# A change to a kernel

A Trainium2 kernel in raw Bass. Each change is traced through the code before it is run; then its result is given, and at the end why.

## The inputs

The reference program's inputs, by name, type and shape:

~~~text
x: float32 [8, 512, 1024]
cond_2048: float32 [8, 1024]
L0_cond_Wq: float32 [16, 512, 32]
L0_cond_Wk: float32 [16, 512, 32]
L0_cond_Wv: float32 [16, 512, 32]
L0_cond_Wo: float32 [512, 512]
L1_cond_coupling: float32 [1024, 1024]
L1_cond_bias: float32 [1024]
~~~

## The kernel

This version passes the check below. Parts that the changes do not touch are left out, as marked.

~~~python
import concourse.bass as bass
from concourse import mybir
from contextlib import ExitStack
F32 = mybir.dt.float32
F16 = mybir.dt.float16
I32 = mybir.dt.int32
ALU = mybir.AluOpType
ACT = mybir.ActivationFunctionType
AX = mybir.AxisListType
P = 128
B = 8
T = 512
N = 1024
NC = N // P
KT = T // P
DK = 32
VROW = 2 * DK
COLS = NC * B
BANK = 512
NBANK = 8
HALVES = N // BANK
TILES = BANK // P
MASKED = -1e30
DT, EPS, ALPHA, BETA, CLAMP = 0.01, 0.08, 0.7, 0.8, 20.0
SHIFT = ALPHA / BETA
STAGES = 4
STEPS = T
RISE = DT / 2 * EPS
STEP = [DT / 2, DT / 2, DT, DT / 6]
THIRD = 5592405 / 2 ** 24
# ... lines 31 to 33 left out
P_SUM = [(k == 0) + 2 * G1[k] + 2 * G2[k] + G3[k] for k in range(3)]
Q_SUM = [-DT * RISE * G2[0], 1 - DT * RISE * G2[1], 2 - DT * RISE * G2[2]]
CHUNKS = [(0, 3), (3, 8)]
NCH = len(CHUNKS)
ORDER = [(0, 0), (0, 1), (1, 0), (1, 1)]
PARTS = 2
SQ = 32
STRIPS = P // SQ
ROWS = PARTS * B
PE_STAGES = 2
UNROLLED = 2
TANH_SCALE = 4096.0
COUP_EXP = 14
DRIVE_LOADS = 8
MATRICES = 4
FILLED = MATRICES + 8
STORE_STEPS = 32
def build(nc, x, x_pt, cond, cond_p, wq, wk, wv, wo, coupling_t, bias_p, out_pt):
    ctx = ExitStack()
    with ctx:
        def sb(name, shape, dt=F32):
            return ctx.enter_context(nc.sbuf_tensor(name, shape, dt))
        def sem(name):
            return ctx.enter_context(nc.semaphore(name))
        drive = sb("drive", [P, T + 2, COLS])
        steps = drive[:, 1:1 + T, :]
        drive_cols = drive[:, :, :].rearrange("p t c -> p (t c)")
        coup = sb("coup", [P, NC, PARTS, STRIPS, NC, SQ], F16)
        tanh_parts = sb("tanh_parts", [P, 2, NC, ROWS], F16)
        turned_sums = sb("turned_sums", [P, NC, SQ])
        xb = sb("xb", [P, KT, N])
        w_qkv = sb("w_qkv", [P, KT, 3 * DK])
        q_aug = sb("q_aug", [P, N])
        k_aug = sb("k_aug", [P, N])
        head_t = sb("head_t", [P, BANK])
        wo_sum = sb("wo_sum", [P, T])
# ... lines 70 to 84 left out
        all_max = sb("all_max", [P, 1])
        top = sb("top", [1, 1])
        power = sb("power", [P, 1])
        inv_power = sb("inv_power", [P, 1])
        coup_scale = sb("coup_scale", [P, 1])
        cond_sb = sb("cond_sb", [P, NC, B])
        bias_sb = sb("bias_sb", [P, NC])
        step_scale = sb("step_scale", [P, STAGES])
        states = iter(range(0, KT * N, COLS))
        def state():
            first = next(states)
            return xb[:, :, :].rearrange("p c n -> p (c n)")[:, first:first + COLS]
        q_st = [state() for s in range(STAGES)]
        q_raw = state()
        half_sum = state()
        tanh_sb = state()
        square = state()
        square0 = state()
        cubic = state()
        base = state()
        z = state()
        z2 = state()
        z3 = state()
        p_st = state()
        p_raw = state()
        bias_b = state()
        drive_b = state()
        drive_p = state()
        g0 = state()
        y = state()
        y_less = state()
        q_share = state()
        rise = [state() for k in (1, 2)]
        q_sum = [state() for k in range(3)]
        p_sum = [state() for k in range(4)]
        z_rest = state()
        ps = ctx.enter_context(nc.psum_tensor("ps", [P, NBANK, BANK], F32))
        score_ps = [ps[:, 0:2, :].rearrange("p a n -> p (a n)"), ps[:, 2:4, :].rearrange("p a n -> p (a n)")]
        turn_ps = [ps[:, 4, :], ps[:, 5, :]]
        head_ps = ps[:, 6, :]
        out_ps = [ps[:, 7, :], ps[:, 6, :]]
        qkv_ps = score_ps[0]
        small_ps = ps[:, 7, :]
        coup_loaded = [sem(f"coup_loaded{c}") for c in range(NC)]
        consts_loaded = sem("consts_loaded")
# ... lines 130 to 145 left out
        setup = sem("setup")
# ... lines 147 to 160 left out
        inv_ready = sem("inv_ready")
        row_scale_ready = sem("row_scale_ready")
        out_done = sem("out_done")
        out_added = sem("out_added")
        product_done = [sem(f"product_done{j}") for j in range(NCH)]
        product_turned = [sem(f"product_turned{j}") for j in range(NCH)]
        half_ready = [sem(f"half_ready{j}") for j in range(NCH)]
        q_next = [sem(f"q_next{j}") for j in range(NCH)]
        tanh_ready = [sem(f"tanh_ready{j}") for j in range(NCH)]
        high_ready = [sem(f"high_ready{j}") for j in range(NCH)]
        parts_ready = [sem(f"parts_ready{j}") for j in range(NCH)]
        square_ready = sem("square_ready")
        cubic_ready = sem("cubic_ready")
        base_ready = sem("base_ready")
        p_ready = sem("p_ready")
        q_share_ready = sem("q_share_ready")
        clipped = sem("clipped")
        square0_ready = sem("square0_ready")
        traced = sem("traced")
        drive_p_ready = sem("drive_p_ready")
        def cols(t, blocks):
            return t[:, B * blocks[0]:B * blocks[1]]
        def by_block(t, blocks):
            return cols(t, blocks).rearrange("p (c b) -> p c b", b=B)
        def product(stage, j):
            w = CHUNKS[j][1] - CHUNKS[j][0]
            return ps[:, NCH * (stage % 2) + j, 0:w * SQ]
        def turned_sum(j, part):
            return turned_sums[:, CHUNKS[j][0]:CHUNKS[j][1], B * part:B * (part + 1)]
        def tanh_part(parity, j, part):
            return tanh_parts[:, parity, CHUNKS[j][0]:CHUNKS[j][1], B * part:B * (part + 1)]
        def coup_stage(c):
            first = T - (NC - c) * N // COLS
            return steps[:, first:first + N // COLS, :].rearrange("p t c -> p (t c)")
        def coup_strip(c, g):
            return coup_stage(c).rearrange("p (c g i) -> p g c i", g=STRIPS, i=SQ)[:, g, :, :]
        def wait_if_any(engine, semaphore, count):
            if not (isinstance(count, int) and count == 0):
                engine.wait_ge(semaphore, count)
        block = ctx.enter_context(nc.Block())
        @block.sync
        def _(sp):
            for i, w in enumerate((wq, wk, wv)):
                sp.dma_start(w_qkv[:, :, DK * i:DK * (i + 1)],
                             w.rearrange("(c p) d -> p c d", p=P)).then_inc(consts_loaded, 16)
            sp.dma_start(cond_sb[:, :, :], cond_p).then_inc(consts_loaded, 16)
            sp.dma_start(bias_sb[:, :], bias_p).then_inc(consts_loaded, 16)
            def load(b):
                wait_if_any(sp, qkv_done, b)
                sp.dma_start(xb[:, :, :], x[bass.ds(b, 1), :, :].rearrange("o (c p) n -> p (o c) n", p=P))\
                  .then_inc(x_loaded, 16)
                wait_if_any(sp, k_ready, b)
                wait_if_any(sp, mask_row_ready, b)
                sp.dma_start(mask_bc[:, :], cond[bass.ds(b, 1), :].broadcast_to([DK + 1, N]))\
                  .then_inc(mask_loaded, 16)
# ... lines 216 to 218 left out
            for i in range(DRIVE_LOADS):
# ... lines 220 to 222 left out
                s = slice(i * T // DRIVE_LOADS, (i + 1) * T // DRIVE_LOADS)
                sp.dma_start(steps[:, s, :], x_pt[:, s, :]).then_inc(drive_loaded, 16)
            with sp.Fori(1, B) as b:
                load(b)
            with sp.Fori(0, T // STORE_STEPS) as i:
                sp.wait_ge(traced, i * STORE_STEPS + (1 + STORE_STEPS))
                sp.dma_start(out_pt[:, bass.ds(i * STORE_STEPS, STORE_STEPS), :],
                             steps[:, bass.ds(i * STORE_STEPS, STORE_STEPS), :]).then_inc(stored, 16)
            sp.wait_ge(stored, 16 * (T // STORE_STEPS))
        @block.gpsimd
        def _(pool):
# ... lines 234 to 237 left out
            nc.gpsimd.affine_select(out=ident[:, :], in_=ident[:, :], compare_op=ALU.not_equal, fill=1.0,
                                    base=0, pattern=[[-1, P]], channel_multiplier=1).then_inc(pool_ready, 1)
            pool.wait_ge(pool_ready, 3)
            nc.gpsimd.affine_select(out=stack[:, :, :], in_=stack[:, :, :], compare_op=ALU.not_equal,
# ... lines 242 to 250 left out
        def _(act):
            act.dma_start(probs[:, :, :].rearrange("p a (c n) -> p (a c) n", n=T),
                          wo.rearrange("(c p) n -> p c n", p=P)).then_inc(wo_loaded, 16)
            def copy_turned(b, t):
                act.wait_ge(turned[1], b * NC + (t + 1))
                q0 = P * (t % TILES)
                if t % TILES == 0:
                    wait_if_any(act, head_done, b * HALVES + t // TILES)
                nc.scalar.activation(probs_t[:, 4:8, q0:q0 + P],
                                     turn_ps[1].rearrange("p (k q) -> p k q", q=P), ACT.Copy)\
                  .then_inc(turned_copied[1], 1)
            def copy_q_v(b):
                act.wait_ge(qkv_done, b + 1)
                nc.scalar.activation(q_aug[0:DK, :], qkv_ps[0:DK, :], ACT.Copy).then_inc(q_ready, 1)
                nc.scalar.activation(v_t[:, :], qkv_ps[2 * DK:3 * DK, :], ACT.Copy).then_inc(v_copied, 1)
            def copy_head(b, half):
                act.wait_ge(head_done, b * HALVES + (half + 1))
                wait_if_any(act, out_done, b * NC + TILES * half)
                nc.scalar.activation(head_t[0:DK, :], head_ps[0:DK, :], ACT.Copy).then_inc(head_ready, 1)
            def attend(b, more):
                for t in range(NC):
                    act.wait_ge(max_ready, b * NC + (t + 1))
                    if t < 2:
                        wait_if_any(act, turned[1], b * NC)
                    else:
                        act.wait_ge(turned[1], b * NC + (t - 1))
                    nc.scalar.activation(probs[:, t % 2, :], score_ps[t % 2], ACT.Exp,
                                         bias=neg_max[:, t:t + 1],
                                         accum_out=row_sum[:, t:t + 1]).then_inc(probs_ready, 1)
                    if t == TILES + 1:
                        copy_head(b, 0)
                    if t >= 1:
                        copy_turned(b, t - 1)
                if more:
                    copy_q_v(b + 1)
                copy_turned(b, NC - 1)
                copy_head(b, 1)
            act.wait_ge(pool_ready, FILLED)
            copy_q_v(0)
            act.wait_ge(scale_ready, 1)
            for c in range(NC):
                for g in range(STRIPS):
                    last = nc.scalar.activation(coup[:, c, 0, g, :, :], coup_strip(c, g), ACT.Copy,
                                                scale=coup_scale[:, 0:1])
                last.then_inc(coup_high, 1)
            attend(0, True)
            with act.Fori(1, B - 1) as b:
                attend(b, True)
            attend(B - 1, False)
            def tanh(q, j, count):
                act.wait_ge(q_next[j], count)
                nc.scalar.activation(cols(tanh_sb, CHUNKS[j]), cols(q, CHUNKS[j]), ACT.Tanh)\
                  .then_inc(tanh_ready[j], 1)
            def split_high(parity, j, count):
                act.wait_ge(tanh_ready[j], count)
                nc.scalar.activation(tanh_part(parity, j, 0), by_block(tanh_sb, CHUNKS[j]), ACT.Copy,
                                     scale=TANH_SCALE).then_inc(high_ready[j], 1)
            for j in range(NCH):
                tanh(q_st[0], j, 1)
                split_high(0, j, 1)
            with act.Fori(1, 1 + STAGES * STEPS, STAGES * UNROLLED) as now:
                for u in range(STAGES * UNROLLED):
                    s, parity = u % STAGES, (u + 1) % 2
                    made = act.snap(now + 1)
                    q = q_st[s + 1] if s + 1 < STAGES else q_raw
                    for j in range(NCH):
                        tanh(q, j, made)
                        split_high(parity, j, made)
                    if s + 1 < STAGES:
                        nc.scalar.activation(square[:, :], q_st[s + 1][:, :], ACT.Square)\
                          .then_inc(square_ready, 2 if s == 0 else 1)
                    if s == 0:
                        nc.scalar.activation(q_share[:, :], q_st[0][:, :], ACT.Copy, scale=1 - THIRD)\
                          .then_inc(q_share_ready, STAGES)
                    now = made
        @block.tensor
        def _(pe):
            pe.wait_ge(stack_ready, 1)
            pe.wait_ge(wo_loaded, 16)
            wo_rows = probs[:, :, :].rearrange("p a (c n) -> p (a c) n", n=T)
            for c in range(KT):
                last = nc.tensor.matmul(head_ps[0:DK, :], stack_sum[:, :], wo_rows[:, c, :],
                                        start=(c == 0), stop=(c == KT - 1))
            last.then_inc(wo_summed, 1)
            def scores(b, t):
                if t == 1:
                    wait_if_any(pe, probs_ready, b * NC)
                if t >= 2:
                    pe.wait_ge(probs_ready, b * NC + (t - 1))
                for h in range(HALVES):
                    last = nc.tensor.matmul(score_ps[t % 2][:, BANK * h:BANK * (h + 1)],
                                            q_aug[:, P * t:P * (t + 1)], k_aug[:, BANK * h:BANK * (h + 1)],
                                            start=True, stop=True)
                last.then_inc(scores_done, 1)
            def turn(b, t):
                pe.wait_ge(probs_ready, b * NC + (t + 1))
                for h in range(2):
# ... lines 348 to 353 left out
                    for k in range(4):
                        kb = 4 * h + k
                        last = nc.tensor.transpose(turn_ps[h][:, P * k:P * (k + 1)],
                                                   probs[:, t % 2, P * kb:P * (kb + 1)], ident[:, :])
                    last.then_inc(turned[h], 1)
            def head(b, half):
                for h in range(2):
                    pe.wait_ge(turned_copied[h], b * NC + TILES * (half + 1))
                if half == 0:
                    wait_if_any(pe, out_added, b * NC)
                else:
                    pe.wait_ge(out_added, b * NC + TILES)
                for k in range(NC):
                    last = nc.tensor.matmul(head_ps[0:DK, :], v_sb[:, k, :], probs_t[:, k, :],
                                            start=(k == 0), stop=(k == NC - 1))
                last.then_inc(head_done, 1)
            def output(b, t):
                pe.wait_ge(head_ready, b * HALVES + (t // TILES + 1))
                if t % TILES >= 2:
                    pe.wait_ge(out_added, b * NC + (t - 1))
                q0 = P * (t % TILES)
                nc.tensor.matmul(out_ps[t % 2], head_t[:, q0:q0 + P], wo_sum[:, :], start=True, stop=True)\
                  .then_inc(out_done, 1)
            def project(b):
                pe.wait_ge(x_loaded, b * 16 + 16)
                if not isinstance(b, int) or b > 0:
                    pe.wait_ge(probs_ready, b * NC - 1)
                for h in range(HALVES):
                    for c in range(KT):
                        last = nc.tensor.matmul(qkv_ps[0:3 * DK, BANK * h:BANK * (h + 1)], w_qkv[:, c, :],
                                                xb[:, c, BANK * h:BANK * (h + 1)],
                                                start=(c == 0), stop=(c == KT - 1))
                last.then_inc(qkv_done, 1)
            def attend(b, more):
                pe.wait_ge(v_copied, b + 1)
                wait_if_any(pe, turned_copied[0], b * NC)
                pe.wait_ge(q_ready, b + 1)
                pe.wait_ge(k_ready, b + 1)
                pe.wait_ge(mask_row_ready, b + 1)
                scores(b, 0)
                for c in range(NC):
                    last = nc.tensor.transpose(turn_ps[0][:, DK * c:DK * (c + 1)],
                                               v_t[:, P * c:P * (c + 1)],
                                               ident[VROW:VROW + DK, VROW:VROW + DK])
                last.then_inc(v_turned, 1)
                for t in range(1, NC):
                    scores(b, t)
                    if t == TILES + 1:
                        head(b, 0)
                    turn(b, t - 1)
                    if t > TILES + 1:
                        output(b, t - TILES - 2)
                if more:
                    project(b + 1)
                turn(b, NC - 1)
                for t in range(2, TILES):
                    output(b, t)
                head(b, 1)
                for t in range(TILES, NC):
                    output(b, t)
# ... lines 414 to 416 left out
            pe.wait_ge(pool_ready, FILLED)
            nc.tensor.transpose(small_ps[0:1, 0:P], all_max[:, :], ident[:, :]).then_inc(max_turned, 1)
            pe.wait_ge(top_ready, 1)
            nc.tensor.matmul(small_ps[:, 0:1], ones_row[:, :], top[:, :], start=True, stop=True)\
# ... lines 421 to 426 left out
            with pe.Fori(1, 1 + STAGES * STEPS, PE_STAGES) as now:
                for s in range(PE_STAGES):
# ... lines 429 to 431 left out
                    for place, (kj, j) in enumerate(ORDER):
# ... lines 433 to 448 left out
                        if left[j] == 0:
                            last.then_inc(product_done[j], 1)
                        if place == len(ORDER) // 2:
                            after = pe.snap(now + 1)
                    now = after
        @block.vector
        def _(dve):
            V = nc.vector
            def axpy(out, a, factor, c, op1=ALU.add):
                return V.scalar_tensor_tensor(out=out, in0=a, scalar=factor, in1=c, op0=ALU.mult, op1=op1)
            dve.wait_ge(pool_ready, MATRICES)
# ... lines 460 to 464 left out
            def row_max(b, t):
                dve.wait_ge(scores_done, b * NC + (t + 1))
                V.tensor_reduce(neg_max[:, t:t + 1], score_ps[t % 2], AX.X, ALU.max, negate=True)\
                 .then_inc(max_ready, 1)
            def copy_turned_low(b, t):
                dve.wait_ge(turned[0], b * NC + (t + 1))
                q0 = P * (t % TILES)
                if t % TILES == 0:
                    wait_if_any(dve, head_done, b * HALVES + t // TILES)
                V.tensor_copy(probs_t[:, 0:4, q0:q0 + P], turn_ps[0].rearrange("p (k q) -> p k q", q=P))\
                 .then_inc(turned_copied[0], 1)
            def scale_rows(b, half):
                r = slice(TILES * half, TILES * (half + 1))
                dve.wait_ge(probs_ready, b * NC + TILES * (half + 1))
                V.reciprocal(inv_sum[:, r], row_sum[:, r]).then_inc(inv_ready, 1)
                dve.wait_ge(inv_ready, b * HALVES + (half + 1))
                V.tensor_tensor(row_scale[:, r].rearrange("p (c o) -> p c o", o=1),
                                inv_sum[:, r].rearrange("p (c o) -> p c o", o=1),
                                cond_sb[:, r, bass.ds(b, 1)], ALU.mult).then_inc(row_scale_ready, 1)
            def add_output(b, t):
                dve.wait_ge(out_done, b * NC + (t + 1))
                dve.wait_ge(row_scale_ready, b * HALVES + (t // TILES + 1))
                column = steps[:, :, bass.ds(b + B * t, 1)].rearrange("p t o -> p (t o)")
                axpy(column, out_ps[t % 2], row_scale[:, t:t + 1], column).then_inc(out_added, 1)
            dve.wait_ge(consts_loaded, 16 * 5)
            dve.wait_ge(pool_ready, FILLED)
            def scale_k(b):
                dve.wait_ge(qkv_done, b + 1)
                dve.wait_ge(mask_loaded, b * 16 + 16)
                axpy(k_aug[0:DK, :], qkv_ps[DK:2 * DK, :], DK ** -0.5, mask_bc[0:DK, :], ALU.mult)\
                    .then_inc(k_ready, 1)
                V.tensor_scalar(k_aug[DK:DK + 1, :], mask_bc[DK:DK + 1, :], -MASKED, MASKED, ALU.mult, ALU.add)\
                 .then_inc(mask_row_ready, 1)
            def attend(b, more):
                dve.wait_ge(v_turned, b + 1)
                V.tensor_copy(v_sb[:, :, :].rearrange("p c d -> p (c d)"), turn_ps[0][:, 0:NC * DK])\
                 .then_inc(v_ready, 1)
                for t in range(NC):
                    row_max(b, t)
                    if t >= 1:
                        copy_turned_low(b, t - 1)
                    if t == TILES + 1:
                        scale_rows(b, 0)
                    if t > TILES + 1:
                        if isinstance(b, int) and b == 0:
                            dve.wait_ge(drive_loaded, 16 * DRIVE_LOADS)
                        add_output(b, t - TILES - 2)
                if more:
                    scale_k(b + 1)
                copy_turned_low(b, NC - 1)
                for t in range(2, TILES):
                    add_output(b, t)
                scale_rows(b, 1)
                for t in range(TILES, NC):
                    add_output(b, t)
            for c in range(NC):
                dve.wait_ge(coup_loaded[c], 16)
                last = V.tensor_reduce(col_max[:, c:c + 1], coup_stage(c), AX.X, ALU.max,
                                       apply_absolute_value=True)
            last.then_inc(maxes_ready, 1)
            dve.wait_ge(maxes_ready, 1)
            V.tensor_reduce(all_max[:, :], col_max[:, :], AX.X, ALU.max).then_inc(maxes_ready, 1)
            scale_k(0)
            dve.wait_ge(max_turned, 1)
            V.tensor_reduce(top[:, :], small_ps[0:1, 0:P], AX.X, ALU.max).then_inc(top_ready, 1)
            dve.wait_ge(max_spread, 1)
            V.tensor_scalar(all_max[:, :], small_ps[:, 0:1], 2.0 ** -100, 2.0 ** 100, ALU.max, ALU.min)\
             .then_inc(setup, 1)
            dve.wait_ge(setup, 1)
            V.tensor_scalar(power[:, :].bitcast(I32), all_max[:, :].bitcast(I32), 0x7f800000, None,
                            ALU.bitwise_and).then_inc(setup, 1)
            dve.wait_ge(setup, 2)
            V.reciprocal(inv_power[:, :], power[:, :]).then_inc(setup, 1)
            dve.wait_ge(setup, 3)
            V.tensor_scalar(coup_scale[:, :], inv_power[:, :], 2.0 ** COUP_EXP, None, ALU.mult)\
             .then_inc(scale_ready, 1)
            for s in range(STAGES):
                last = V.tensor_scalar(step_scale[:, s:s + 1], power[:, :], 2.0 ** -COUP_EXP,
                                       STEP[s] / TANH_SCALE, ALU.mult, ALU.mult)
            last.then_inc(setup, 1)
            dve.wait_ge(scale_ready, 1)
            for c in range(NC):
                dve.wait_ge(coup_high, c + 1)
                for g in range(STRIPS):
                    last = V.scalar_tensor_tensor(out=coup[:, c, 1, g, :, :], in0=coup_strip(c, g),
                                                  scalar=coup_scale[:, 0:1], in1=coup[:, c, 0, g, :, :],
                                                  op0=ALU.mult, op1=ALU.subtract)
                last.then_inc(coup_low, 1)
            attend(0, True)
            with dve.Fori(1, B - 1) as b:
                attend(b, True)
            attend(B - 1, False)
            V.memset(ps[:, 0:2 * NCH, :].rearrange("p a n -> p (a n)"), 0.0)
            V.tensor_copy(q_st[0][:, :], cond_sb[:, :, :].rearrange("p c b -> p (c b)"))
            V.tensor_scalar(p_st[:, :], cond_sb[:, :, :].rearrange("p c b -> p (c b)"), -SHIFT, None, ALU.add)
            V.memset(z[:, :], 0.0).then_inc(setup, 1)
            dve.wait_ge(setup, 5)
            for c in range(NC):
                last = V.tensor_scalar(cols(bias_b, (c, c + 1)), cols(z, (c, c + 1)), bias_sb[:, c:c + 1],
                                       -SHIFT, ALU.add, ALU.add)
            last.then_inc(setup, 1)
            dve.wait_ge(setup, 6)
            for j in range(NCH):
                V.engine_nop().then_inc(q_next[j], 1)
            V.tensor_tensor(drive_b[:, :], steps[:, 0, :], bias_b[:, :], ALU.add).then_inc(setup, 1)
            dve.wait_ge(setup, 7)
            V.tensor_tensor(drive_p[:, :], drive_b[:, :], p_st[:, :], ALU.subtract)\
             .then_inc(drive_p_ready, 1)
            def turn_product(s, j, now):
                dve.wait_ge(product_done[j], now)
                V.transpose(turned_sums[:, CHUNKS[j][0]:CHUNKS[j][1], :].rearrange("p c r -> p (c r)"),
                            product(s, j)).then_inc(product_turned[j], 1)
            def add_high(s, j, now):
                if j == 0:
                    dve.wait_ge(base_ready, now)
                dve.wait_ge(product_turned[j], now)
                axpy(by_block(half_sum, CHUNKS[j]), turned_sum(j, 0), step_scale[:, s:s + 1],
                     by_block(base, CHUNKS[j])).then_inc(half_ready[j], 1)
            def add_low(s, j, now):
                dve.wait_ge(half_ready[j], now)
                out = q_st[s + 1] if s + 1 < STAGES else q_raw
                axpy(by_block(out, CHUNKS[j]), turned_sum(j, 1), step_scale[:, s:s + 1],
                     by_block(half_sum, CHUNKS[j])).then_inc(q_next[j], 1)
            def split_low(parity, j, made):
                dve.wait_ge(high_ready[j], made)
                axpy(tanh_part(parity, j, 1), by_block(tanh_sb, CHUNKS[j]), TANH_SCALE,
                     tanh_part(parity, j, 0), ALU.subtract).then_inc(parts_ready[j], 1)
            def cubic_of(stage, count):
                dve.wait_ge(square_ready if stage else square0_ready, count)
                V.scalar_tensor_tensor(out=cubic[:, :], in0=(square if stage else square0)[:, :], scalar=-3.0,
                                       in1=q_st[stage][:, :], op0=ALU.add, op1=ALU.mult)\
                 .then_inc(cubic_ready, 1)
            def base_of(stage, made):
                dve.wait_ge(cubic_ready, made)
                axpy(base[:, :], cubic[:, :], -STEP[stage] / 3, [z, z2, z3, z][stage][:, :])\
                    .then_inc(base_ready, 1)
            def z_of_first():
                axpy(z[:, :], drive_p[:, :], DT / 2, q_st[0][:, :])
            def z_of_second():
                axpy(z2[:, :], g0[:, :], -DT / 2 * RISE, z[:, :])
            def y_of():
                axpy(y[:, :], drive_p[:, :], DT, q_st[0][:, :])
            def y_less_g0():
                axpy(y_less[:, :], g0[:, :], -DT * RISE * G1[0], y[:, :])
            def z_of_third():
                axpy(z3[:, :], rise[0][:, :], -DT * RISE * G1[1], y_less[:, :])
            def rise_of(stage):
                V.tensor_tensor(rise[stage - 1][:, :], q_st[stage][:, :], q_st[0][:, :], ALU.subtract)
            def q_sum_g0():
                axpy(q_sum[0][:, :], g0[:, :], Q_SUM[0] / (DT / 2), drive_p[:, :])
            def q_sum_r1():
                axpy(q_sum[1][:, :], q_sum[0][:, :], DT / 2 / Q_SUM[1], rise[0][:, :])
            def q_sum_r2():
                axpy(q_sum[2][:, :], rise[1][:, :], Q_SUM[2] / Q_SUM[1], q_sum[1][:, :])
            def z_without_last(now):
                dve.wait_ge(q_share_ready, now)
                axpy(z_rest[:, :], q_sum[2][:, :], THIRD * Q_SUM[1], q_share[:, :])
            def z_of_last(made):
                dve.wait_ge(q_next[NCH - 1], made)
                axpy(z[:, :], q_st[3][:, :], THIRD, z_rest[:, :])
            def g0_of():
                axpy(g0[:, :], p_st[:, :], -BETA, q_st[0][:, :])
            def p_sum_g0():
                axpy(p_sum[0][:, :], g0[:, :], P_SUM[0], q_st[0][:, :], ALU.subtract)
            def p_sum_r(k):
                axpy(p_sum[k][:, :], rise[k - 1][:, :], P_SUM[k], p_sum[k - 1][:, :])
            def p_sum_q3():
                V.tensor_tensor(p_sum[3][:, :], p_sum[2][:, :], q_st[3][:, :], ALU.add)
            def p_next():
                axpy(p_raw[:, :], p_sum[3][:, :], DT / 6 * EPS, p_st[:, :])
            def clip_p():
                V.tensor_scalar(p_st[:, :], p_raw[:, :], -CLAMP - SHIFT, CLAMP - SHIFT, ALU.max, ALU.min)\
                 .then_inc(p_ready, STAGES)
            def look_ahead(at):
                V.tensor_tensor(drive_b[:, :], drive_cols[:, bass.ds(at, COLS)], bias_b[:, :], ALU.add)
            def drive_less_p(now):
                dve.wait_ge(p_ready, now)
                V.tensor_tensor(drive_p[:, :], drive_b[:, :], p_st[:, :], ALU.subtract)
            def clip_q(made):
                dve.wait_ge(q_next[NCH - 1], made)
                V.tensor_scalar(q_st[0][:, :], q_raw[:, :], -CLAMP, CLAMP, ALU.max, ALU.min)\
                 .then_inc(clipped, 1)
            def square_of_clipped(steps_done):
                dve.wait_ge(clipped, steps_done)
                V.tensor_tensor(square0[:, :], q_st[0][:, :], q_st[0][:, :], ALU.mult)\
                 .then_inc(square0_ready, 1)
            def trace(at):
                at = drive_cols[:, bass.ds(at, COLS)]
                V.tensor_tensor(at, at, q_st[0][:, :], ALU.add).then_inc(traced, 1)
            dve.wait_ge(drive_p_ready, 1)
            z_of_first()
            V.tensor_tensor(square0[:, :], q_st[0][:, :], q_st[0][:, :], ALU.mult).then_inc(setup, 1)
            for j in range(NCH):
                split_low(0, j, 1)
            dve.wait_ge(setup, 8)
            V.scalar_tensor_tensor(out=cubic[:, :], in0=square0[:, :], scalar=-3.0, in1=q_st[0][:, :],
                                   op0=ALU.add, op1=ALU.mult).then_inc(cubic_ready, 1)
            base_of(0, 1)
            def stage(s, now):
                parity = (s + 1) % 2
                made = after(now)
                if s == 2:
                    rise_of(2)
                if s == 3:
                    p_sum_q3()
                turn_product(s, 0, now)
                add_high(s, 0, now)
                add_low(s, 0, now)
                if s == 0:
                    g0_of()
                if s == 1:
                    rise_of(1)
                if s == 2:
                    q_sum_r2()
                if s == 3:
                    p_next()
                turn_product(s, 1, now)
                if s == 0:
                    y_of()
                if s == 1:
                    p_sum_g0()
                if s == 2:
                    p_sum_r(2)
                if s == 3:
                    look_ahead((now + STAGES) * (COLS // STAGES))
                    steps_done = steps_until(now)
                add_high(s, 1, now)
                if s == 2:
                    z_without_last(now)
                split_low(parity, 0, made)
                add_low(s, 1, now)
                if s == 0:
                    z_of_second()
                    y_less_g0()
                if s == 1:
                    z_of_third()
                    q_sum_r1()
                if s == 2:
                    trace((now - 3) * (COLS // STAGES))
                if s == 3:
                    clip_p()
                    drive_less_p(now)
                    clip_q(made)
                split_low(parity, 1, made)
                if s == 0:
                    q_sum_g0()
                if s == 1:
                    p_sum_r(1)
                if s == 2:
                    z_of_last(made)
                if s == 3:
                    square_of_clipped(steps_done)
                    z_of_first()
                    cubic_of(0, steps_done)
                else:
                    cubic_of(s + 1, made)
                base_of((s + 1) % STAGES, made)
                return made
            def after(now):
                return now + 1 if isinstance(now, int) else dve.snap(now + 1)
            def steps_until(now):
                return now // STAGES if isinstance(now, int) else dve.snap(now >> 2)
            order = [(s + 1) % STAGES for s in range(STAGES)] * UNROLLED
            stage(0, 1)
# ... lines 729 to 735 left out
def kernel(x, cond_2048, L0_cond_Wq, L0_cond_Wk, L0_cond_Wv, L0_cond_Wo, L1_cond_coupling, L1_cond_bias):
# ... lines 737 to 755 left out
    args = [nc.dram_tensor(f"in_{k}", a.shape, mybir.dt.from_np(a.dtype), kind="ExternalInput").ap()
            for k, a in arrays.items()]
    out = nc.dram_tensor("out_pt", (P, T, COLS), F32, kind="ExternalOutput").ap()
# ... lines 759 to 763 left out
~~~

## The check

Each version is built for the chip and then run in the instruction-level simulator with its race detector on. The run must end, and the outputs must be finite and agree with the reference within bounds. A version can fail by a data race, a semaphore race, a deadlock, NaN or inf, wrong values, a read of memory that it has not written, or a refusal by the build. The simulator fills memory that was never written with NaN and refuses most reads of bytes that still belong to an earlier tile.

## Change 1, to the kernel above

~~~diff
--- before.py
+++ after.py
@@ -42,8 +42,9 @@
 ROWS = PARTS * B
 PE_STAGES = 2
 UNROLLED = 2
-TANH_SCALE = 4096.0
 COUP_EXP = 14
+TANH_EXP = 20
+STATE_EXP = COUP_EXP + TANH_EXP
 DRIVE_LOADS = 8
 MATRICES = 4
 FILLED = MATRICES + 8
@@ -60,7 +61,6 @@
         drive_cols = drive[:, :, :].rearrange("p t c -> p (t c)")
         coup = sb("coup", [P, NC, PARTS, STRIPS, NC, SQ], F16)
         tanh_parts = sb("tanh_parts", [P, 2, NC, ROWS], F16)
-        turned_sums = sb("turned_sums", [P, NC, SQ])
         xb = sb("xb", [P, KT, N])
         w_qkv = sb("w_qkv", [P, KT, 3 * DK])
         q_aug = sb("q_aug", [P, N])
@@ -89,19 +89,19 @@
         coup_scale = sb("coup_scale", [P, 1])
         cond_sb = sb("cond_sb", [P, NC, B])
         bias_sb = sb("bias_sb", [P, NC])
-        step_scale = sb("step_scale", [P, STAGES])
+        rho = sb("rho", [P, 1])
+        inv_rho = sb("inv_rho", [P, 1])
+        limits = sb("limits", [P, 4])
         states = iter(range(0, KT * N, COLS))
         def state():
             first = next(states)
             return xb[:, :, :].rearrange("p c n -> p (c n)")[:, first:first + COLS]
         q_st = [state() for s in range(STAGES)]
         q_raw = state()
-        half_sum = state()
         tanh_sb = state()
         square = state()
         square0 = state()
         cubic = state()
-        base = state()
         z = state()
         z2 = state()
         z3 = state()
@@ -118,6 +118,9 @@
         q_sum = [state() for k in range(3)]
         p_sum = [state() for k in range(4)]
         z_rest = state()
+        first = next(states)
+        terms = xb[:, :, :].rearrange("p c n -> p (c n)")[:, first:first + NC * (B + SQ)]\
+            .rearrange("p (c k) -> p c k", k=B + SQ)
         ps = ctx.enter_context(nc.psum_tensor("ps", [P, NBANK, BANK], F32))
         score_ps = [ps[:, 0:2, :].rearrange("p a n -> p (a n)"), ps[:, 2:4, :].rearrange("p a n -> p (a n)")]
         turn_ps = [ps[:, 4, :], ps[:, 5, :]]
@@ -164,7 +167,6 @@
         out_added = sem("out_added")
         product_done = [sem(f"product_done{j}") for j in range(NCH)]
         product_turned = [sem(f"product_turned{j}") for j in range(NCH)]
-        half_ready = [sem(f"half_ready{j}") for j in range(NCH)]
         q_next = [sem(f"q_next{j}") for j in range(NCH)]
         tanh_ready = [sem(f"tanh_ready{j}") for j in range(NCH)]
         high_ready = [sem(f"high_ready{j}") for j in range(NCH)]
@@ -185,8 +187,14 @@
         def product(stage, j):
             w = CHUNKS[j][1] - CHUNKS[j][0]
             return ps[:, NCH * (stage % 2) + j, 0:w * SQ]
-        def turned_sum(j, part):
-            return turned_sums[:, CHUNKS[j][0]:CHUNKS[j][1], B * part:B * (part + 1)]
+        def turned_product(j):
+            return terms[:, CHUNKS[j][0]:CHUNKS[j][1], B:B + SQ]
+        def summands(j):
+            return terms[:, CHUNKS[j][0]:CHUNKS[j][1], 0:B * (1 + PARTS)].rearrange("p c (k b) -> p c b k", b=B)
+        def base_terms():
+            return terms[:, :, 0:B]
+        def all_blocks(t):
+            return t.rearrange("p (c b) -> p c b", b=B)
         def tanh_part(parity, j, part):
             return tanh_parts[:, parity, CHUNKS[j][0]:CHUNKS[j][1], B * part:B * (part + 1)]
         def coup_stage(c):
@@ -299,15 +307,17 @@
             attend(B - 1, False)
             def tanh(q, j, count):
                 act.wait_ge(q_next[j], count)
-                nc.scalar.activation(cols(tanh_sb, CHUNKS[j]), cols(q, CHUNKS[j]), ACT.Tanh)\
-                  .then_inc(tanh_ready[j], 1)
-            def split_high(parity, j, count):
+                nc.scalar.activation(cols(tanh_sb, CHUNKS[j]), cols(q, CHUNKS[j]), ACT.Tanh,
+                                     scale=rho[:, 0:1]).then_inc(tanh_ready[j], 1)
+            def split_high(stage, parity, j, count):
                 act.wait_ge(tanh_ready[j], count)
                 nc.scalar.activation(tanh_part(parity, j, 0), by_block(tanh_sb, CHUNKS[j]), ACT.Copy,
-                                     scale=TANH_SCALE).then_inc(high_ready[j], 1)
+                                     scale=STEP[stage] * 2.0 ** TANH_EXP).then_inc(high_ready[j], 1)
             for j in range(NCH):
                 tanh(q_st[0], j, 1)
-                split_high(0, j, 1)
+                split_high(0, 0, j, 1)
+            nc.scalar.activation(square0[:, :], q_st[0][:, :], ACT.Square, scale=rho[:, 0:1])\
+              .then_inc(square0_ready, 1)
             with act.Fori(1, 1 + STAGES * STEPS, STAGES * UNROLLED) as now:
                 for u in range(STAGES * UNROLLED):
                     s, parity = u % STAGES, (u + 1) % 2
@@ -315,10 +325,14 @@
                     q = q_st[s + 1] if s + 1 < STAGES else q_raw
                     for j in range(NCH):
                         tanh(q, j, made)
-                        split_high(parity, j, made)
+                        split_high((s + 1) % STAGES, parity, j, made)
                     if s + 1 < STAGES:
-                        nc.scalar.activation(square[:, :], q_st[s + 1][:, :], ACT.Square)\
+                        nc.scalar.activation(square[:, :], q_st[s + 1][:, :], ACT.Square, scale=rho[:, 0:1])\
                           .then_inc(square_ready, 2 if s == 0 else 1)
+                    else:
+                        act.wait_ge(clipped, act.snap(now >> 2))
+                        nc.scalar.activation(square0[:, :], q_st[0][:, :], ACT.Square, scale=rho[:, 0:1])\
+                          .then_inc(square0_ready, 1)
                     if s == 0:
                         nc.scalar.activation(q_share[:, :], q_st[0][:, :], ACT.Copy, scale=1 - THIRD)\
                           .then_inc(q_share_ready, STAGES)
@@ -528,7 +542,7 @@
             dve.wait_ge(max_turned, 1)
             V.tensor_reduce(top[:, :], small_ps[0:1, 0:P], AX.X, ALU.max).then_inc(top_ready, 1)
             dve.wait_ge(max_spread, 1)
-            V.tensor_scalar(all_max[:, :], small_ps[:, 0:1], 2.0 ** -100, 2.0 ** 100, ALU.max, ALU.min)\
+            V.tensor_scalar(all_max[:, :], small_ps[:, 0:1], 2.0 ** -60, 2.0 ** 100, ALU.max, ALU.min)\
              .then_inc(setup, 1)
             dve.wait_ge(setup, 1)
             V.tensor_scalar(power[:, :].bitcast(I32), all_max[:, :].bitcast(I32), 0x7f800000, None,
@@ -538,9 +552,11 @@
             dve.wait_ge(setup, 3)
             V.tensor_scalar(coup_scale[:, :], inv_power[:, :], 2.0 ** COUP_EXP, None, ALU.mult)\
              .then_inc(scale_ready, 1)
-            for s in range(STAGES):
-                last = V.tensor_scalar(step_scale[:, s:s + 1], power[:, :], 2.0 ** -COUP_EXP,
-                                       STEP[s] / TANH_SCALE, ALU.mult, ALU.mult)
+            V.tensor_scalar(rho[:, :], power[:, :], 2.0 ** -STATE_EXP, None, ALU.mult)
+            V.tensor_scalar(inv_rho[:, :], inv_power[:, :], 2.0 ** STATE_EXP, None, ALU.mult)
+            for i, limit in enumerate((-CLAMP, CLAMP, -CLAMP - SHIFT, CLAMP - SHIFT)):
+                last = V.tensor_scalar(limits[:, i:i + 1], inv_power[:, :], 2.0 ** STATE_EXP, limit,
+                                       ALU.mult, ALU.mult)
             last.then_inc(setup, 1)
             dve.wait_ge(scale_ready, 1)
             for c in range(NC):
@@ -555,39 +571,39 @@
                 attend(b, True)
             attend(B - 1, False)
             V.memset(ps[:, 0:2 * NCH, :].rearrange("p a n -> p (a n)"), 0.0)
-            V.tensor_copy(q_st[0][:, :], cond_sb[:, :, :].rearrange("p c b -> p (c b)"))
-            V.tensor_scalar(p_st[:, :], cond_sb[:, :, :].rearrange("p c b -> p (c b)"), -SHIFT, None, ALU.add)
+            dve.wait_ge(setup, 4)
+            V.tensor_scalar(q_st[0][:, :], cond_sb[:, :, :].rearrange("p c b -> p (c b)"), inv_rho[:, 0:1], None,
+                            ALU.mult)
+            V.tensor_scalar(p_st[:, :], cond_sb[:, :, :].rearrange("p c b -> p (c b)"), -SHIFT, inv_rho[:, 0:1],
+                            ALU.add, ALU.mult)
             V.memset(z[:, :], 0.0).then_inc(setup, 1)
             dve.wait_ge(setup, 5)
+            for j in range(NCH):
+                V.engine_nop().then_inc(q_next[j], 1)
             for c in range(NC):
-                last = V.tensor_scalar(cols(bias_b, (c, c + 1)), cols(z, (c, c + 1)), bias_sb[:, c:c + 1],
+                last = V.tensor_scalar(cols(y, (c, c + 1)), cols(z, (c, c + 1)), bias_sb[:, c:c + 1],
                                        -SHIFT, ALU.add, ALU.add)
             last.then_inc(setup, 1)
             dve.wait_ge(setup, 6)
-            for j in range(NCH):
-                V.engine_nop().then_inc(q_next[j], 1)
-            V.tensor_tensor(drive_b[:, :], steps[:, 0, :], bias_b[:, :], ALU.add).then_inc(setup, 1)
+            V.tensor_scalar(bias_b[:, :], y[:, :], inv_rho[:, 0:1], None, ALU.mult).then_inc(setup, 1)
             dve.wait_ge(setup, 7)
+            axpy(drive_b[:, :], steps[:, 0, :], inv_rho[:, 0:1], bias_b[:, :]).then_inc(setup, 1)
+            dve.wait_ge(setup, 8)
             V.tensor_tensor(drive_p[:, :], drive_b[:, :], p_st[:, :], ALU.subtract)\
              .then_inc(drive_p_ready, 1)
             def turn_product(s, j, now):
                 dve.wait_ge(product_done[j], now)
-                V.transpose(turned_sums[:, CHUNKS[j][0]:CHUNKS[j][1], :].rearrange("p c r -> p (c r)"),
-                            product(s, j)).then_inc(product_turned[j], 1)
-            def add_high(s, j, now):
+                V.transpose(turned_product(j), product(s, j).rearrange("p (c r) -> p c r", r=SQ))\
+                 .then_inc(product_turned[j], 1)
+            def sum_terms(s, j, now):
                 if j == 0:
                     dve.wait_ge(base_ready, now)
                 dve.wait_ge(product_turned[j], now)
-                axpy(by_block(half_sum, CHUNKS[j]), turned_sum(j, 0), step_scale[:, s:s + 1],
-                     by_block(base, CHUNKS[j])).then_inc(half_ready[j], 1)
-            def add_low(s, j, now):
-                dve.wait_ge(half_ready[j], now)
                 out = q_st[s + 1] if s + 1 < STAGES else q_raw
-                axpy(by_block(out, CHUNKS[j]), turned_sum(j, 1), step_scale[:, s:s + 1],
-                     by_block(half_sum, CHUNKS[j])).then_inc(q_next[j], 1)
-            def split_low(parity, j, made):
+                V.tensor_reduce(by_block(out, CHUNKS[j]), summands(j), AX.X, ALU.add).then_inc(q_next[j], 1)
+            def split_low(stage, parity, j, made):
                 dve.wait_ge(high_ready[j], made)
-                axpy(tanh_part(parity, j, 1), by_block(tanh_sb, CHUNKS[j]), TANH_SCALE,
+                axpy(tanh_part(parity, j, 1), by_block(tanh_sb, CHUNKS[j]), STEP[stage] * 2.0 ** TANH_EXP,
                      tanh_part(parity, j, 0), ALU.subtract).then_inc(parts_ready[j], 1)
             def cubic_of(stage, count):
                 dve.wait_ge(square_ready if stage else square0_ready, count)
@@ -596,9 +612,11 @@
                  .then_inc(cubic_ready, 1)
             def base_of(stage, made):
                 dve.wait_ge(cubic_ready, made)
-                axpy(base[:, :], cubic[:, :], -STEP[stage] / 3, [z, z2, z3, z][stage][:, :])\
+                axpy(base_terms(), all_blocks(cubic), -STEP[stage] / 3, all_blocks([z, z2, z3, z][stage]))\
                     .then_inc(base_ready, 1)
-            def z_of_first():
+            def z_of_first(steps_done=None):
+                if steps_done is not None:
+                    dve.wait_ge(drive_p_ready, after(steps_done))
                 axpy(z[:, :], drive_p[:, :], DT / 2, q_st[0][:, :])
             def z_of_second():
                 axpy(z2[:, :], g0[:, :], -DT / 2 * RISE, z[:, :])
@@ -633,92 +651,84 @@
             def p_next():
                 axpy(p_raw[:, :], p_sum[3][:, :], DT / 6 * EPS, p_st[:, :])
             def clip_p():
-                V.tensor_scalar(p_st[:, :], p_raw[:, :], -CLAMP - SHIFT, CLAMP - SHIFT, ALU.max, ALU.min)\
+                V.tensor_scalar(p_st[:, :], p_raw[:, :], limits[:, 2:3], limits[:, 3:4], ALU.max, ALU.min)\
                  .then_inc(p_ready, STAGES)
             def look_ahead(at):
-                V.tensor_tensor(drive_b[:, :], drive_cols[:, bass.ds(at, COLS)], bias_b[:, :], ALU.add)
+                axpy(drive_b[:, :], drive_cols[:, bass.ds(at, COLS)], inv_rho[:, 0:1], bias_b[:, :])
             def drive_less_p(now):
                 dve.wait_ge(p_ready, now)
-                V.tensor_tensor(drive_p[:, :], drive_b[:, :], p_st[:, :], ALU.subtract)
+                V.tensor_tensor(drive_p[:, :], drive_b[:, :], p_st[:, :], ALU.subtract)\
+                 .then_inc(drive_p_ready, 1)
             def clip_q(made):
                 dve.wait_ge(q_next[NCH - 1], made)
-                V.tensor_scalar(q_st[0][:, :], q_raw[:, :], -CLAMP, CLAMP, ALU.max, ALU.min)\
+                V.tensor_scalar(q_st[0][:, :], q_raw[:, :], limits[:, 0:1], limits[:, 1:2], ALU.max, ALU.min)\
                  .then_inc(clipped, 1)
-            def square_of_clipped(steps_done):
-                dve.wait_ge(clipped, steps_done)
-                V.tensor_tensor(square0[:, :], q_st[0][:, :], q_st[0][:, :], ALU.mult)\
-                 .then_inc(square0_ready, 1)
             def trace(at):
                 at = drive_cols[:, bass.ds(at, COLS)]
-                V.tensor_tensor(at, at, q_st[0][:, :], ALU.add).then_inc(traced, 1)
+                axpy(at, q_st[0][:, :], rho[:, 0:1], at).then_inc(traced, 1)
             dve.wait_ge(drive_p_ready, 1)
             z_of_first()
-            V.tensor_tensor(square0[:, :], q_st[0][:, :], q_st[0][:, :], ALU.mult).then_inc(setup, 1)
             for j in range(NCH):
-                split_low(0, j, 1)
-            dve.wait_ge(setup, 8)
-            V.scalar_tensor_tensor(out=cubic[:, :], in0=square0[:, :], scalar=-3.0, in1=q_st[0][:, :],
-                                   op0=ALU.add, op1=ALU.mult).then_inc(cubic_ready, 1)
+                split_low(0, 0, j, 1)
+            cubic_of(0, 1)
             base_of(0, 1)
             def stage(s, now):
-                parity = (s + 1) % 2
+                following = (s + 1) % STAGES
+                parity = following % 2
                 made = after(now)
-                if s == 2:
-                    rise_of(2)
                 if s == 3:
-                    p_sum_q3()
+                    steps_done = steps_until(now)
                 turn_product(s, 0, now)
-                add_high(s, 0, now)
-                add_low(s, 0, now)
                 if s == 0:
                     g0_of()
-                if s == 1:
-                    rise_of(1)
-                if s == 2:
-                    q_sum_r2()
-                if s == 3:
-                    p_next()
-                turn_product(s, 1, now)
-                if s == 0:
-                    y_of()
                 if s == 1:
                     p_sum_g0()
                 if s == 2:
                     p_sum_r(2)
                 if s == 3:
-                    look_ahead((now + STAGES) * (COLS // STAGES))
-                    steps_done = steps_until(now)
-                add_high(s, 1, now)
+                    p_next()
+                sum_terms(s, 0, now)
+                if s == 0:
+                    y_of()
+                if s == 1:
+                    z_of_third()
                 if s == 2:
                     z_without_last(now)
-                split_low(parity, 0, made)
-                add_low(s, 1, now)
+                if s == 3:
+                    look_ahead((now + STAGES) * (COLS // STAGES))
+                turn_product(s, 1, now)
+                if s == 1:
+                    q_sum_r1()
+                if s == 2:
+                    trace((now - 3) * (COLS // STAGES))
+                sum_terms(s, 1, now)
+                split_low(following, parity, 0, made)
                 if s == 0:
                     z_of_second()
                     y_less_g0()
-                if s == 1:
-                    z_of_third()
-                    q_sum_r1()
-                if s == 2:
-                    trace((now - 3) * (COLS // STAGES))
-                if s == 3:
-                    clip_p()
-                    drive_less_p(now)
-                    clip_q(made)
-                split_low(parity, 1, made)
-                if s == 0:
                     q_sum_g0()
                 if s == 1:
                     p_sum_r(1)
+                if s == 3:
+                    clip_p()
+                    clip_q(made)
+                    drive_less_p(now)
+                split_low(following, parity, 1, made)
+                if s == 0:
+                    rise_of(1)
+                if s == 1:
+                    rise_of(2)
                 if s == 2:
                     z_of_last(made)
+                    p_sum_q3()
                 if s == 3:
-                    square_of_clipped(steps_done)
-                    z_of_first()
-                    cubic_of(0, steps_done)
+                    z_of_first(steps_done)
+                    cubic_of(0, after(steps_done))
                 else:
                     cubic_of(s + 1, made)
-                base_of((s + 1) % STAGES, made)
+                base_of(following, made)
+                if s == 1:
+                    q_sum_r2()
                 return made
             def after(now):
                 return now + 1 if isinstance(now, int) else dve.snap(now + 1)
~~~

### Trace

1. The hunks, in order.
 - Constants: `TANH_SCALE` goes; `TANH_EXP = 20` and `STATE_EXP = 34` arrive.
 - Buffers: `turned_sums`, `step_scale`, `half_sum` and `base` go; `rho`, `inv_rho`, `limits` and `terms` (inside `xb`) arrive. `half_ready` goes.
 - Helpers: `turned_product`, `summands`, `base_terms` and `all_blocks`.
 - ScalarE: tanh and squares read `rho`; the split scale becomes per-stage; `square0` moves here, behind `clipped`.
 - VectorE setup: lower clamp 2^-60, scaled `q_st[0]`, `p_st`, `bias_b` and `drive_b`, with `setup` counts shifted.
 - VectorE stage: one `sum_terms` replaces two axpys; the transpose output is strided; `drive_p_ready` is incremented each step; small operations are reordered.

2. Does `terms` fit and stay unaliased? The states are 4 `q_st`, `q_raw`, `tanh_sb`, `square`, `square0`, `cubic`, `z`, `z2`, `z3`, `p_st`, `p_raw`, `bias_b`, `drive_b`, `drive_p`, `g0`, `y`, `y_less`, `q_share`, 2 `rise`, 3 `q_sum`, 4 `p_sum` and `z_rest`, which is 31. Then `first` = 31*64 = 1984. The size is 8*40 = 320, ending at 2304 of 4096. No later `state()` call follows, so nothing overlaps.

3. `terms` contents: a block has 40 columns. 0:8 is the base, 8:40 is the transposed 32. `summands` reads 0:24, split `(k b)` with k=3: base, high rows 0:8, low rows 8:16. Columns 24:40 are written and unread. All 24 read columns have writers: `base_of` and `turn_product`. The k step is 8 elements along one partition, which is legal.

4. Transpose operands: the output is [128, w, 32] with row step 40 and the input is [128, w, 32] from PSUM, w = 3 or 5. The partition is dim 0 in both and each inner run is one 32-element block. VectorE transposes 32x32 blocks, so each block lands in its own slot. `tensor_reduce` takes [128, w, 8, 3] into [128, w, 8], all fp32. The Trainium skill does not say how the builder checks these ranks, so a small risk stays.

5. Scaling. `coup` carries 2^14/power and tanh carries STEP*2^20, so the product carries 2^34/power = `inv_rho`, with STEP already in. The largest STEP is 0.01, giving 10486, below the fp16 maximum; `coup` is below 32768. `p_st` = (cond - SHIFT)*`inv_rho`; `bias_b` = (0 + bias - SHIFT)*`inv_rho`; `drive_b` = steps*`inv_rho` + `bias_b`. g0, the z, y, q_sum and p_sum forms are linear in scaled values. Square uses `rho`, so `(square - 3) * q` keeps one factor. The trace multiplies by `rho`. `limits` columns 0,1 serve q and 2,3 serve p, matching `clip_q` and `clip_p`.

6. Overflow? At power = 2^-60, `inv_rho` = 2^94. A state of 20 is about 2^98.3, the cubic adds a factor of about 400, near 2^107, below fp32 range. At power 2^100, `inv_rho` = 2^-66. Both are finite.

7. Setup counts: 1, 2, 3, then `limits` 4. `dve.wait_ge(setup, 4)` covers `rho`, `inv_rho` and `limits`. The z memset gives 5, y 6, `bias_b` 7, `drive_b` 8, then `drive_p` reads after wait 8. `y` is written whole by the eight `cols` calls before `bias_b` reads it. The `q_next` nops follow wait 5, so `q_st[0]`, written before the memset, is complete for ScalarE, and `rho` likewise.

8. `half_ready` removal takes its wait away. The only consumer was `add_low` reading `half_sum`; `sum_terms` waits `base_ready` and `product_turned[j]`, the two inputs it has. For j=1 the base was waited for at j=0.

9. Same-engine reads after writes matter, since the Trainium skill's VectorE page says the drain does not make them safe. Stage 0: `g0` is written before turn 1; `product_turned[1]` is waited before `z_of_second`, `y_less_g0` and `q_sum_g0`; `y` is also before turn 1. `rise_of(1)` reads `q_st[1]`; `high_ready[1]` at made follows `q_next[1]` through ScalarE's tanh. `base_of(1)` reads z2 behind `cubic_ready`.

10. Stage 1: `z_of_third` reads `rise[0]` and `y_less`, both before the cubic, and `base_ready` was waited. `p_sum_g0` comes before turn 1, so `p_sum_r(1)` is covered by `product_turned[1]`. `rise_of(2)` precedes `cubic_of(2)`; `q_sum_r2` follows `base_of(2)`, which waited `cubic_ready`, so `rise[1]` is visible.

11. Stage 2: `z_without_last` reads `q_sum[2]`, issued before turn 0; `product_turned[0]` was waited. `p_sum_r(2)` sits between turn 0 and turn 1, so `product_turned[1]` covers it for `p_sum_q3`. `z_of_last` waits `q_next[1]`, after `z_rest`. `base_of(3)` reads z behind `cubic_ready`.

12. Stage 3: `p_next` reads `p_sum[3]`, covered by `cubic_ready`. `clip_p` reads `p_raw`, issued before turn 1. `clip_q` waits `q_next[1]`. `drive_less_p` waits `p_ready >= now`: first 4 against 4. `z_of_first(1)` waits `drive_p_ready >= 2`: setup gave 1, this step gives 2. That increment also follows `clip_q`, so `q_st[0]` is complete.

13. `square0`: setup gives `square0_ready` 1, used by `cubic_of(0, 1)`. In the loop ScalarE at u=3 has now=4, waits `clipped >= 1`, and makes the count 2; VectorE waits `after(1)` = 2. At u=7, now=8, clipped 2, count 3. The last step has now=2048: clipped 512, count 513. These agree.

14. Is there a cycle at stage 3? ScalarE issues both tanh and high splits before waiting `clipped`. VectorE reaches `clip_q` after needing only `high_ready[0]` and `q_next[1]`. No cycle forms.

15. Cross-engine overwrites. `q_st[0]` is rewritten only after VectorE has seen `q_share_ready` (stage 2) and the previous `square0_ready`. `square0` is rewritten after `clipped`, which follows the earlier `cubic_of(0)`. `tanh_sb` chunk j is rewritten after `q_next[j]`, whose `sum_terms` follows the previous `split_low` of that chunk. `square` is rewritten after both `q_next`, later than the previous cubic.

16. PSUM: `split_low` for both chunks still comes after both `turn_product` calls, so a PE gate on `parts_ready` keeps its meaning. PE's own waits and the VectorE loop tail are left out; their text is unchanged.

17. Rows: first `look_ahead` at (4+4)*16 = 128, row 2, i.e. `steps[1]`. Last is 2052*16, row 513, inside T+2 rows. The trace starts at row 0 as `(3-3)*16`. Indices are unchanged.

18. Weighing: no order, count or scale breaks in the printed lines. The riskiest new access is ScalarE reading `q_st[0]` for `square0`, closed by `act.wait_ge(clipped, act.snap(now >> 2))`. What remains is the builder's view of the strided transpose and the 4-dimensional reduce. The forecast is that it passes.

Verdict before the run: it passes the check (chance of passing: 84 in 100).

### Result

The version passed the check. It also gave the right result on a Trainium2 chip.

## Why change 1 passed

A near version failed with a data race:

~~~text
RaceCondition: Single-core race (core 0)
READ(xb) without proper synchronization with prior op WRITE(xb) which is DVE instruction #375, but this READ is only synchronized with DVE instructions through #374.
Prior Instruction I-1873 : DVE TensorTensor wait:S[p_ready]>=R[DVE_tmp_1833] out=[dt.float32@xb_set+1024:[[4096, 128], [1, 64]]] in=[dt.float32@xb_set+960:[[4096, 128], [1, 64]], dt.float32@xb_set+768:[[4096, 128], [1, 64]]] op=AluOpType.subtract 
[cut]
~~~

From that version to this one:

~~~diff
--- before.py
+++ after.py
@@ -617,5 +617,5 @@
             def z_of_first(steps_done=None):
                 if steps_done is not None:
-                    dve.wait_ge(clipped, steps_done)
+                    dve.wait_ge(drive_p_ready, after(steps_done))
                 axpy(z[:, :], drive_p[:, :], DT / 2, q_st[0][:, :])
             def z_of_second():
@@ -658,5 +658,6 @@
             def drive_less_p(now):
                 dve.wait_ge(p_ready, now)
-                V.tensor_tensor(drive_p[:, :], drive_b[:, :], p_st[:, :], ALU.subtract)
+                V.tensor_tensor(drive_p[:, :], drive_b[:, :], p_st[:, :], ALU.subtract)\
+                 .then_inc(drive_p_ready, 1)
             def clip_q(made):
                 dve.wait_ge(q_next[NCH - 1], made)
~~~

The most breakable place is the end of stage 3. The order is `clip_p`, `clip_q`, `drive_less_p`, `split_low(following, parity, 1, made)`, then `z_of_first(steps_done)`, which reads both `drive_p` and `q_st[0]`. `clipped` is incremented by `clip_q`, one VectorE instruction before the write of `drive_p`, so it cannot cover that write.

The near version waited on `clipped`. Its message names a DVE subtract into `xb_set+1024` from `+960` and `+768`. With 64-column states these are states 16, 15 and 12: `drive_p`, `drive_b`, `p_st`, so #375 is `drive_less_p`. Synchronization reached only #374, which fits `clip_q`. The reader is cut off and is likely `z_of_first`.

Here `drive_less_p` increments `drive_p_ready`. Setup makes it 1, the first step 2, and `dve.wait_ge(drive_p_ready, after(steps_done))` asks for 1 + 1 = 2. Being later in the queue, it follows `clip_q`, so `q_st[0]` is covered too.

The deciding rule is in the message and agrees with the Trainium skill's VectorE page: the drain does not make a same-engine read after a write safe. That page also says one intervening VectorE op removes the staleness, and `split_low` lies between, so harm to the near version on a chip is unclear; not run.

The trace in hindsight. Step 12 decided it: it asks whether `drive_p` is visible to `z_of_first`, closes that with `drive_p_ready >= 2`, and sees that the increment also follows `clip_q`.

One step is false. Step 14 says VectorE reaches `clip_q` "after needing only `high_ready[0]` and `q_next[1]`". It also waits on `product_done`, `base_ready` and `product_turned` in that stage. The conclusion stands, since ScalarE issues both splits before its wait on `clipped`.

Step 16 rested on left-out PE waits. The pass settles the doubts in steps 4 and 18 about the strided transpose and the reduce over `summands`; the chip run was right as well.

To carry over. To carry over: when small VectorE operations are reordered around a clip, check for each operand of a later same-engine read, if no explicit drain stands between it and that operand's last writer, that the awaited semaphore is incremented by that writer or by a later compute instruction in the queue, or by another engine that has itself waited for such an increment, as `high_ready[1]` follows `q_next[1]` here.
